# A change to a kernel

A Trainium2 kernel in Tile. Each change is traced through the code before it is run; then its result is given, and at the end why.

## The inputs

From the reference program:

~~~python
kernel_name = 'mk_flamingo_gated_d4_seqx_r8_a0c88b'
~~~

The reference program's inputs, by name, type and shape:

~~~text
x: float32 [8, 256, 128]
ctx_1024: float32 [8, 256, 128]
g_xattn: float32 [4]
g_ffn: float32 [4]
L0_xattn_random_features: float32 [8, 32]
L0_ffn_W_qkv: float32 [128, 384]
L0_ffn_b_qkv: float32 [384]
L0_ffn_W_gate: float32 [128, 8]
L0_ffn_b_gate: float32 [8]
L0_ffn_W_experts: float32 [8, 128, 128]
L0_ffn_b_experts: float32 [8, 128]
L1_xattn_Wq: float32 [128, 512]
L1_xattn_Wkv: float32 [128, 1024]
L1_xattn_Wout: float32 [512, 128]
L1_xattn_bout: float32 [128]
L1_ffn_w_router: float32 [128, 8]
L1_ffn_fc1_w: float32 [8, 128, 256]
L1_ffn_fc2_w: float32 [8, 128, 128]
L1_ffn_gate_w: float32 [128, 256]
L1_ffn_up_w: float32 [128, 256]
L1_ffn_down_w: float32 [256, 128]
L2_xattn_Wq: float32 [128, 128]
L2_xattn_bq: float32 [128]
L2_xattn_Wk: float32 [128, 128]
L2_xattn_bk: float32 [128]
L2_xattn_Wv: float32 [128, 128]
L2_xattn_bv: float32 [128]
L2_xattn_Wo: float32 [128, 128]
L2_xattn_bo: float32 [128]
L2_ffn_shared_w1: float32 [128, 512]
L2_ffn_shared_b1: float32 [512]
L2_ffn_shared_w2: float32 [512, 128]
L2_ffn_shared_b2: float32 [128]
L2_ffn_router_w: float32 [128, 8]
L2_ffn_router_b: float32 [8]
L2_ffn_exp_w1: float32 [8, 128, 512]
L2_ffn_exp_b1: float32 [8, 512]
L2_ffn_exp_w2: float32 [8, 512, 128]
L2_ffn_exp_b2: float32 [8, 128]
L3_xattn_Wq: float32 [128, 128]
L3_xattn_bq: float32 [128]
L3_xattn_Wk: float32 [128, 128]
L3_xattn_bk: float32 [128]
L3_xattn_Wv: float32 [128, 128]
L3_xattn_bv: float32 [128]
L3_xattn_Wo: float32 [128, 128]
L3_xattn_bo: float32 [128]
L3_ffn_sim_matrix: float32 [128, 16]
L3_ffn_gates: float32 [16]
L3_ffn_q_proj: float32 [16, 128, 128]
L3_ffn_k_proj: float32 [16, 128, 128]
L3_ffn_v_proj: float32 [16, 128, 128]
L3_ffn_o_proj: float32 [16, 128, 128]
~~~

## The kernel

This version passes the check below. Parts that the changes do not touch are left out, as marked.

~~~python
import math
from contextlib import ExitStack
import concourse.bass as bass
import concourse.tile as tile
from concourse import bass_isa, mybir
from concourse.masks import make_identity
from concourse._compat import with_exitstack
F32 = mybir.dt.float32
U32 = mybir.dt.uint32
AF = mybir.ActivationFunctionType
ALU = mybir.AluOpType
AX = mybir.AxisListType
P = 128
D = 128
B = 8
S = 256
NG = 4
NT = 4
W = NT * P
LN_EPS = 1e-5
LOWEST = -3.4028234663852886e38
PSUM = bass.MemoryType.PSUM
@with_exitstack
def gated_blocks_kernel(ctx: ExitStack, tc: tile.TileContext, a, out, sublayers=8):
    nc = tc.nc
    ctx.enter_context(nc.allow_non_contiguous_dma(reason="small biases"))
    const = ctx.enter_context(tc.tile_pool(name="const", bufs=1))
    wts = ctx.enter_context(tc.tile_pool(name="wts", bufs=1))
    act = ctx.enter_context(tc.tile_pool(name="act", bufs=2))
    small = ctx.enter_context(tc.tile_pool(name="small", bufs=4))
    psum = ctx.enter_context(tc.tile_pool(name="psum", bufs=2, space=PSUM))
    def cst(shape, name, dt=F32):
        return const.tile(shape, dt, tag=name, name=name)
    def wt(shape, name, tag=None):
        return wts.tile(shape, F32, tag=tag or name, name=name)
    def ps(tag):
        if tag in ("s", "t"):
            return pair()[:, 0:512]
        return psum.tile([P, 512], F32, tag=f"ps_{tag}", name=f"ps_{tag}")
    def pair():
        return psum.tile([P, 1024], F32, tag="ps_s", name="ps_s")
    def load(dst, src):
        nc.sync.dma_start(out=dst, in_=src)
    xs = []
    for g in range(NG):
        xg = cst([P, NT, D], f"x{g}")
        load(xg, a["x"].flatten_outer_dims()[g * W : (g + 1) * W, :].rearrange("(t p) d -> p t d", p=P))
        xs.append(xg)
    def big():
        return wts.tile([P, 8192], F32, tag="big", name="big")
    big0 = big()
    ctx_tok = big0[:, 0:2048].rearrange("p (n d) -> p n d", d=D)
    ctx_sq = big0[:, 2048:4096]
    for g in range(NG):
        load(
            ctx_tok[:, g * NT : (g + 1) * NT, :],
            a["ctx_1024"].flatten_outer_dims()[g * W : (g + 1) * W, :].rearrange("(t p) d -> p t d", p=P),
        )
    ident = cst([P, P], "ident")
    make_identity(nc, ident)
    ones_row = cst([1, P], "ones_row")
    nc.gpsimd.memset(ones_row, 1.0)
    ones_sq = cst([P, P], "ones_sq")
    nc.gpsimd.memset(ones_sq, 1.0)
    neg_half = cst([P, 16], "neg_half")
    nc.gpsimd.memset(neg_half, -0.5)
    keep = cst([P, P], "keep")
    nc.gpsimd.affine_select(
        out=keep, in_=ones_sq, pattern=[[1, P]], compare_op=ALU.is_ge, fill=0.0, base=0, channel_multiplier=-1
    )
    hmask = cst([P, 16], "hmask")
    nc.gpsimd.affine_select(
        out=hmask, in_=ones_sq[:, 0:16], pattern=[[-8, 16]], compare_op=ALU.is_ge, fill=0.0, base=0, channel_multiplier=1
    )
    nc.gpsimd.affine_select(
        out=hmask, in_=hmask, pattern=[[8, 16]], compare_op=ALU.is_ge, fill=0.0, base=7, channel_multiplier=-1
    )
    bmask = cst([P, 4, 9], "bmask")
    nc.gpsimd.affine_select(
        out=bmask.rearrange("p j d -> p (j d)"), in_=ones_sq[:, 0:36], pattern=[[-32, 4], [0, 9]],
        compare_op=ALU.is_ge, fill=0.0, base=0, channel_multiplier=1,
    )
    nc.gpsimd.affine_select(
        out=bmask.rearrange("p j d -> p (j d)"), in_=bmask.rearrange("p j d -> p (j d)"), pattern=[[32, 4], [0, 9]],
        compare_op=ALU.is_ge, fill=0.0, base=31, channel_multiplier=-1,
    )
    aug = cst([P, 1], "aug")
    aug4 = cst([P, 4], "aug4")
    nc.gpsimd.affine_select(
        out=aug4, in_=ones_sq[:, 0:4], pattern=[[-32, 4]], compare_op=ALU.is_equal, fill=0.0, base=-8, channel_multiplier=1
    )
    nc.vector.tensor_reduce(aug, aug4, AX.X, ALU.add)
    nmzs = [cst([P, 2, 4, 4, 32], f"nmz{i}") for i in range(2)]
    for nmz in nmzs:
        nc.gpsimd.memset(nmz, 0.0)
    iota_i = cst([P, 16], "iota_i", mybir.dt.int32)
    nc.gpsimd.iota(iota_i, pattern=[[1, 16]], base=0, channel_multiplier=0)
    iota = cst([P, 16], "iota")
    nc.gpsimd.tensor_copy(iota, iota_i)
    tgx = cst([P, 4], "tgx")
    tgf = cst([P, 4], "tgf")
    for t, n in ((tgx, "g_xattn"), (tgf, "g_ffn")):
        raw = small.tile([P, 4], F32, tag="graw", name="graw", bufs=2)
        load(raw, a[n].partition_broadcast(P))
        nc.scalar.activation(t, raw, AF.Tanh)
    def staged(src, rows, cols):
        t = act.tile([P, 384], F32, tag="stage", name="stage")
        load(t[0:rows, 0:cols], src)
        return t[0:rows, 0:cols]
    def padded(name, tag):
        t = wt([P, 16, 32], name, tag)
        nc.gpsimd.memset(t, 0.0)
        return t
    def padded_bias(src, name):
        t = wt([P, 4], name)
        nc.gpsimd.memset(t, 0.0)
        for r in range(4):
            load(t[32 * r : 32 * r + 8, :], src.rearrange("(c r d) -> r d c", r=4, d=8)[r])
        return t
    def bcast(src, name, n):
        t = wt([P, n], name)
        load(t, src.partition_broadcast(P))
        return t
    def row(src, name):
        t = wt([1, src.shape[0]], name)
        load(t, src.unsqueeze(0))
        return t
    dm_scale = 128.0 ** (-0.25)
# ... lines 129 to 133 left out
    nc.gpsimd.tensor_tensor(
        bd, hmask.unsqueeze(2).to_broadcast([P, 16, 32]), rf.unsqueeze(1).to_broadcast([P, 16, 32]), ALU.mult
    )
    hmask_n = wt([P, 16], "hmask_n")
    nc.vector.tensor_scalar_mul(hmask_n, hmask, -0.5 * dm_scale * dm_scale)
    bdh = wt([P, 16, 32], "bdh")
    nc.vector.tensor_copy(bdh, hmask_n.unsqueeze(2).to_broadcast([P, 16, 32]))
    bdf = bd.rearrange("p h m -> p (h m)")
    bdhf = bdh.rearrange("p h m -> p (h m)")
    def head_weights(wq, bq, wk, bk, wv, bv, n, tags):
        r = {}
        for w, b, k in ((wq, bq, "q"), (wk, bk, "k")):
            r["w" + k] = padded(f"w{k}{n}", tags[k])
            nc.gpsimd.tensor_copy(r["w" + k][:, :, 0:8], w.rearrange("p (h d) -> p h d", d=8))
            r["b" + k] = padded_bias(b, f"b{k}{n}")
        r["wv"] = wt([P, D], f"wv{n}")
        nc.gpsimd.tensor_copy(r["wv"], wv)
        r["bv"] = bcast(bv, f"bv{n}", D)
        return r
    def transposed(src):
        st = staged(src, P, D)
        pt = ps("m")
        nc.tensor.transpose(pt[:, 0:P], st, ident)
        t = act.tile([P, 384], F32, tag="stage", name="stage_t")
        nc.vector.tensor_copy(t[:, 0:P], pt[:, 0:P])
        return t[:, 0:P]
# ... lines 160 to 172 left out
    def layer_norm(g):
        xg = xs[g]
        st = small.tile([P, NT, 6], F32, tag="st", name="st", bufs=2)
        mv = small.tile([P, NT, 2], F32, tag="mv", name="mv", bufs=2)
# ... lines 177 to 179 left out
        ve = small.tile([P, NT], F32, tag="ve", name="ve")
        nc.vector.tensor_scalar_add(ve, mv[:, :, 1], LN_EPS)
        rstd = small.tile([P, NT], F32, tag="rstd", name="rstd")
        nc.gpsimd.tensor_tensor(rstd, ve, neg_half[:, 0:NT], ALU.pow)
        xn = act.tile([P, NT, D], F32, tag="xn", name="xn")
        pt = ps("m")
        for t in range(NT):
            nc.vector.tensor_scalar(
                xn[:, t, :], xg[:, t, :], mv[:, t, 0:1], rstd[:, t : t + 1], ALU.subtract, ALU.mult
            )
            nc.tensor.transpose(pt[:, t * P : (t + 1) * P], xn[:, t, :], ident)
        xnT = act.tile([P, W], F32, tag="xnT", name="xnT")
        nc.scalar.copy(xnT, pt)
        return xn, xnT
    def add_gated(g, t, src, gate):
        nc.vector.scalar_tensor_tensor(xs[g][:, t, :], src, gate, xs[g][:, t, :], ALU.mult, ALU.add)
    def heads_T(w, src, bias, scale, tag):
        dst = act.tile([P, 4, W], F32, tag=tag, name=tag)
        wf = w.rearrange("p h d -> p (h d)") if len(w.shape) == 3 else w
        for c in range(4):
            pp = ps("m")
            nc.tensor.matmul(pp, lhsT=wf[:, c * P : (c + 1) * P], rhs=src, start=True, stop=True)
            if bias is not None:
                nc.vector.tensor_scalar(dst[:, c, :], pp, bias[:, c : c + 1], scale, ALU.add, ALU.mult)
            elif scale != 1.0:
                nc.scalar.mul(dst[:, c, :], pp, scale)
            else:
                nc.scalar.copy(dst[:, c, :], pp)
        return dst
    def values16(w, srcT, bias, width=9):
        va = act.tile([P, 2, 16, width], F32, tag="va", name="va")
        if width > 9:
            nc.gpsimd.memset(va[:, :, :, 8:width], 0.0)
        nc.gpsimd.memset(va[:, :, :, 8:9], 1.0)
        pp = ps("m")
        for t in range(2):
# ... lines 216 to 218 left out
        for t in range(2):
            nc.vector.tensor_tensor(
                va[:, t, :, 0:8],
                pp[:, t * P : (t + 1) * P].rearrange("p (h d) -> p h d", d=8),
                bias.rearrange("p (h d) -> p h d", d=8),
                ALU.add,
            )
        return va
    def softmax_pair(sp, rounds):
        e = act.tile([P, 2, S], F32, tag="e", name="e", bufs=3)
        if not rounds:
            nm = small.tile([P, 2], F32, tag="nm", name="nm")
            nc.vector.tensor_reduce(nm, sp, AX.X, ALU.max, negate=True)
            for j in range(2):
                nc.scalar.activation(e[:, j, :], sp[:, j, :], AF.Exp, bias=nm[:, j : j + 1])
            return e
        s = act.tile([P, 2, S], F32, tag="s", name="s", bufs=2)
        nc.scalar.copy(s, sp)
        wk = act.tile([P, 2, S], F32, tag="wk", name="wk", bufs=2)
        nm = small.tile([P, 2], F32, tag="nm", name="nm")
        for j in range(2):
            for i in range(rounds):
                src = s if i == 0 else wk
                m8 = small.tile([P, 8], F32, tag="m8", name="m8")
                nc.vector.max(m8, src[:, j, :])
                if i == 0:
                    nc.gpsimd.tensor_scalar_mul(nm[:, j : j + 1], m8[:, 0:1], -1.0)
                    nc.scalar.activation(e[:, j, :], s[:, j, :], AF.Exp, bias=nm[:, j : j + 1])
                nc.vector.match_replace(wk[:, j, :], m8, src[:, j, :], LOWEST)
            nc.vector.scalar_tensor_tensor(
                e[:, j, :], wk[:, j, :], LOWEST, e[:, j, :], ALU.is_equal, ALU.mult
            )
        return e
    def transposed_pair(e, on_act):
        pt = ps("t").rearrange("p (j n q) -> p j n q", j=2, n=2)
        for j in range(2):
            for n in range(2):
                nc.tensor.transpose(pt[:, j, n, :], e[:, j, n * P : (n + 1) * P], ident)
        eT = act.tile([P, 2, 2, P], F32, tag="eT", name="eT", bufs=2)
        if on_act:
            nc.scalar.copy(eT, pt)
        else:
            nc.vector.tensor_copy(eT, pt)
        return eT
    def in_stages(items, *stages):
        held = {}
        n = len(items)
        for i in range(n + len(stages) - 1):
            for k, stage in enumerate(stages):
                if 0 <= i - k < n:
                    held[i - k] = stage(items[i - k], held.get(i - k))
            held.pop(i - len(stages) + 1, None)
    def attention(prepare, done, rows, dh, rounds):
        R = P // rows
        n_o = 4 * R if 4 * R * (dh + 1) <= 512 else 2 * R
        ready = {}
        live = {}
        def scores(it, _):
            g, bb, qc, cp, r = it
            if g not in ready:
# ... lines 279 to 291 left out
            return softmax_pair(sp, rounds)
        def turn(it, e):
            return transposed_pair(e, on_act=bool(rounds))
        def weigh(it, eT):
# ... lines 296 to 299 left out
            if r == 0 and cp == 0:
                live["o_sb"] = act.tile([P, 4 * R, dh], F32, tag="o_sb", name="o_sb")
# ... lines 302 to 313 left out
            if r == R - 1 and (cp == 1 or n_o < 4 * R):
                h0 = 0 if n_o == 4 * R else cp * n_o
                ov = o[:, 0 : n_o * (dh + 1)].rearrange("p (h d) -> p h d", d=dh + 1)
                rec = small.tile([P, 16], F32, tag="rec", name="rec")
# ... lines 318 to 331 left out
    def attention_T(prepare, done):
        n_b = 0
        for g in range(NG):
            qT, kT, vas = prepare(g)
            for bb in range(2):
                k0 = bb * S
                nmz = nmzs[n_b % 2]
                n_b += 1
                for qc in range(2):
                    q0 = k0 + qc * P
                    for cp in range(2):
                        for rp in range(2):
                            sp = pair().rearrange("p (r c k) -> p r c k", r=2, c=2)
                            for j in range(2):
                                for i in range(2):
                                    rs = slice(32 * (2 * rp + i), 32 * (2 * rp + i) + 32)
                                    nc.tensor.matmul(
                                        sp[:, i, j, :],
                                        lhsT=qT[rs, 2 * cp + j, q0 : q0 + P],
                                        rhs=kT[rs, 2 * cp + j, k0 : k0 + S],
                                        start=True,
                                        stop=True,
                                    )
                            nc.vector.tensor_reduce(
                                nmz[:, qc, 2 * cp : 2 * cp + 2, 2 * rp : 2 * rp + 2, 8].rearrange("p c r -> p r c"),
                                sp, AX.X, ALU.max, negate=True,
                            )
                pt = pair().rearrange("p (c q) -> p c q", c=4)
                for c in range(4):
                    for qc in range(2):
                        nc.tensor.transpose(
                            pt[:, c, qc * P : (qc + 1) * P], nmz[:, qc, c].rearrange("p r d -> p (r d)"), ident
                        )
                nc.vector.tensor_tensor(qT[:, :, k0 : k0 + S], qT[:, :, k0 : k0 + S], pt, ALU.add)
                oTs = []
                for cp in range(2):
                    o = ps("o").rearrange("p (c q) -> p c q", c=2)
                    for j in range(2):
                        c = 2 * cp + j
                        es = []
                        for rp in range(2):
                            sp = pair().rearrange("p (r n q) -> p r n q", r=2, n=2)
                            for n in range(2):
                                for i in range(2):
                                    rs = slice(32 * (2 * rp + i), 32 * (2 * rp + i) + 32)
                                    nc.tensor.matmul(
                                        sp[:, i, n, :],
                                        lhsT=kT[rs, c, k0 + n * P : k0 + (n + 1) * P],
                                        rhs=qT[rs, c, k0 : k0 + S],
                                        start=True,
                                        stop=True,
                                    )
                            e = act.tile([P, 2, 2, S], F32, tag="e", name="eT2", bufs=3)
                            nc.scalar.activation(e, sp, AF.Exp)
                            es.append(e)
                        for n in range(2):
                            for r in range(4):
                                nc.tensor.matmul(
                                    o[32 * r : 32 * r + 32, j, :],
                                    lhsT=vas[bb][:, n, 4 * c + r, :],
                                    rhs=es[r // 2][:, r % 2, n, :],
                                    start=(n == 0),
                                    stop=(n == 1),
                                )
                    oT = act.tile([P, 2, S], F32, tag="oT2", name="oT2", bufs=2)
                    nc.scalar.copy(oT, o)
                    oTs.append(oT)
                for qc in range(2):
                    pn = ps("m").rearrange("p (c r d) -> p c r d", c=4, r=4)
                    for c in range(4):
                        nc.tensor.transpose(
                            pn[:, c].rearrange("p r d -> p (r d)"), oTs[c // 2][:, c % 2, qc * P : (qc + 1) * P], ident
                        )
                    rec = small.tile([P, 4, 4], F32, tag="rec", name="rec")
                    nc.vector.reciprocal(rec, pn[:, :, :, 8])
                    o_sb = act.tile([P, 4, 4, 8], F32, tag="o_sb", name="o_sb")
                    nc.vector.tensor_tensor(
                        o_sb, pn[:, :, :, 0:8], rec.unsqueeze(3).to_broadcast([P, 4, 4, 8]), ALU.mult
                    )
                    done(g, 2 * bb + qc, o_sb.rearrange("p c r d -> p (c r d)"))
    def top2(lg, E):
        m8 = small.tile([P, NT, 8], F32, tag="r_m8", name="r_m8", bufs=2)
        ix = small.tile([P, NT, 8], U32, tag="r_ix", name="r_ix", bufs=2)
# ... lines 415 to 417 left out
        fx = small.tile([P, NT, 2], F32, tag="r_fx", name="r_fx", bufs=2)
        nc.vector.tensor_copy(fx, ix[:, :, 0:2])
        io = iota[:, 0:E].unsqueeze(1).to_broadcast([P, NT, E])
        one = small.tile([P, NT, E], F32, tag="r_one", name="r_one", bufs=2)
        sel = small.tile([P, NT, E], F32, tag="r_sel", name="r_sel", bufs=2)
        for k, t in ((0, one), (1, sel)):
            nc.vector.tensor_tensor(t, io, fx[:, :, k : k + 1].to_broadcast([P, NT, E]), ALU.is_equal)
        nc.vector.tensor_tensor(sel, sel, one, ALU.add)
        return sel, m8
    def per_token(v, E):
        return v.unsqueeze(2).to_broadcast([P, NT, E])
    def rt(name, E):
        return small.tile([P, NT, E], F32, tag=name, name=name, bufs=2)
    def router_logits(xnT, w, E):
        pl = ps("m")[:, 0 : NT * E].rearrange("p (t e) -> p t e", e=E)
        for t in range(NT):
            nc.tensor.matmul(pl[:, t, :], lhsT=xnT[:, t * P : (t + 1) * P], rhs=w, start=True, stop=True)
        return pl
    def exp_shifted(lg, mx, E):
        d = rt("r_d", E)
        nc.vector.tensor_tensor(d, lg, per_token(mx, E), ALU.subtract)
        ex = rt("r_ex", E)
        nc.scalar.activation(ex, d, AF.Exp)
        return ex
    def over_sum(ex, E, eps=0.0, of=None):
        sm = small.tile([P, NT], F32, tag="r_sm", name="r_sm", bufs=2)
        nc.vector.tensor_reduce(sm, ex if of is None else of, AX.X, ALU.add)
        if eps:
            nc.vector.tensor_scalar_add(sm, sm, eps)
        rc = small.tile([P, NT], F32, tag="r_rc", name="r_rc", bufs=2)
        nc.vector.reciprocal(rc, sm)
        w = rt("r_w", E)
        nc.vector.tensor_tensor(w, ex, per_token(rc, E), ALU.mult)
        return w
    def softmax_experts(lg, E):
        mx = small.tile([P, NT], F32, tag="r_mx", name="r_mx", bufs=2)
        nc.vector.tensor_reduce(mx, lg, AX.X, ALU.max)
        return over_sum(exp_shifted(lg, mx, E), E)
    def rows_of(w, E):
        pt = ps("m")
        for t in range(NT):
            nc.tensor.matmul(pt[0:E, t * P : (t + 1) * P], lhsT=w[:, t, :], rhs=ident, start=True, stop=True)
        wT = act.tile([16, W], F32, tag="wT", name="wT")
        nc.scalar.copy(wT[0:E, :], pt[0:E, :])
        return wT[0:E, :]
    def scaled_T(src, w, E):
        dst = act.tile([P, 16, P], F32, tag="xe", name="xe")
        for e0 in range(0, E, 4):
            dg = act.tile([P, 4, P], F32, tag="dg", name="dg", bufs=2)
            nc.gpsimd.tensor_tensor(
                dg,
                ident.unsqueeze(1).to_broadcast([P, 4, P]),
                w[:, e0 : e0 + 4].unsqueeze(2).to_broadcast([P, 4, P]),
                ALU.mult,
            )
            pp = ps("s")
# ... lines 474 to 477 left out
            else:
                nc.scalar.copy(ev, pp)
        return dst
    def out_proj(g, t, o_sb, chunks, w, bias, gate):
        pt = ps("t")
        for c in range(chunks):
            nc.tensor.transpose(pt[:, c * P : (c + 1) * P], o_sb[:, c * P : (c + 1) * P], ident)
        oT = act.tile([P, 512], F32, tag="oT", name="oT")
        nc.scalar.copy(oT[:, 0 : chunks * P], pt[:, 0 : chunks * P])
        po = ps("m")
        for c in range(chunks):
            nc.tensor.matmul(
                po[:, 0:D], lhsT=oT[:, c * P : (c + 1) * P], rhs=w[:, c, :], start=(c == 0), stop=False
            )
        nc.tensor.matmul(po[:, 0:D], lhsT=ones_row, rhs=bias, start=False, stop=True)
        add_gated(g, t, po[:, 0:D], gate)
    ctxT = cst([P, NG * W], "ctxT")
    hk = ps("o")
    for g in range(NG):
        pt = ps("t")
        for t in range(NT):
            nc.tensor.transpose(pt[:, t * P : (t + 1) * P], ctx_tok[:, g * NT + t, :], ident)
        sl = slice(g * W, (g + 1) * W)
        nc.vector.tensor_copy(ctxT[:, sl], pt)
        nc.scalar.activation(ctx_sq[:, sl], ctxT[:, sl], AF.Square)
        for t in range(NT):
            n = g * NT + t
            nc.tensor.matmul(
                hk[:, n * 16 : (n + 1) * 16], lhsT=ctx_sq[:, n * P : (n + 1) * P], rhs=hmask_n, start=True, stop=True
            )
    k_top = cst([P, 1], "k_top")
    nc.vector.tensor_reduce(k_top, hk[:, 0:256], AX.X, ALU.max)
    k_stab = cst([P, 1], "k_stab")
    nc.gpsimd.partition_all_reduce(k_stab, k_top, P, bass_isa.ReduceOp.max)
    nk_stab = cst([P, 1], "nk_stab")
    nc.vector.tensor_scalar_mul(nk_stab, k_stab, -1.0)
    K_EPS = 1e-4
    NC2 = 1.0 / 32.0
    def features(g):
        xn, xnT = layer_norm(g)
        sl = slice(g * W, (g + 1) * W)
        qf = act.tile([P, 4, W], F32, tag="qT", name="qf")
        kf = act.tile([P, 4, W], F32, tag="kT", name="kf")
        for c in range(4):
            cs = slice(c * P, (c + 1) * P)
            pq = ps("m")
            nc.tensor.matmul(pq, lhsT=bdf[:, cs], rhs=xnT, start=True, stop=True)
            nc.scalar.activation(qf[:, c, :], pq, AF.Exp)
            pk = ps("t")
            nc.tensor.matmul(pk, lhsT=bdf[:, cs], rhs=ctxT[:, sl], start=True, stop=False)
            nc.tensor.matmul(pk, lhsT=bdhf[:, cs], rhs=ctx_sq[:, sl], start=False, stop=True)
            nc.scalar.activation(kf[:, c, :], pk, AF.Exp, bias=nk_stab)
            nc.gpsimd.tensor_scalar(qf[:, c, :], qf[:, c, :], K_EPS, NC2, ALU.add, ALU.mult)
            nc.gpsimd.tensor_scalar(kf[:, c, :], kf[:, c, :], K_EPS, 1.0, ALU.add, ALU.mult)
        batches = []
        for bb in range(2):
            n0 = g * NT + 2 * bb
            va = act.tile([P, 2, 16, 9], F32, tag="va", name="va0")
            nc.gpsimd.memset(va[:, :, :, 8:9], 1.0)
            for t in range(2):
                nc.gpsimd.tensor_copy(
                    va[:, t, :, 0:8], ctx_tok[:, n0 + t, :].rearrange("p (h d) -> p h d", d=8)
                )
            pk = ps("m")
            ts = slice(n0 * P, (n0 + 1) * P)
            nc.tensor.matmul(pk, lhsT=ctxT[:, ts], rhs=bdf, start=True, stop=False)
            nc.tensor.matmul(pk, lhsT=ctx_sq[:, ts], rhs=bdhf, start=False, stop=True)
            kt = act.tile([P, 512], F32, tag="e", name="kt", bufs=3)
            nc.scalar.activation(kt, pk, AF.Exp, bias=nk_stab)
            nc.vector.tensor_scalar_add(kt, kt, K_EPS)
            pst = ps("t")
            for c in range(4):
                nc.tensor.matmul(
                    pst[:, c * 36 : (c + 1) * 36],
                    lhsT=kt[:, c * P : (c + 1) * P],
                    rhs=va[:, 0, 4 * c : 4 * c + 4, :].rearrange("p h d -> p (h d)"),
                    start=True,
                    stop=True,
                )
            state = act.tile([P, 4, 36], F32, tag="state", name="state")
            nc.vector.tensor_tensor(
                state,
                pst[:, 0:144].rearrange("p (c d) -> p c d", c=4),
                bmask.rearrange("p j d -> p (j d)").unsqueeze(1).to_broadcast([P, 4, 36]),
                ALU.mult,
            )
            batches.append((va, state))
        return qf, kf, batches
    feats = {}
    live0 = {}
    def masked_products(it, _):
        g, bb, qc, r = it
        if g not in feats:
            feats[g] = features(g)
        qf, kf, _ = feats[g]
        rs = slice(32 * r, 32 * r + 32)
        t = 2 * bb + qc
        tk = slice(t * P, (t + 1) * P)
        pa = ps("s").rearrange("p (c q) -> p c q", c=4)
        for c in range(4):
            nc.tensor.matmul(pa[:, c, :], lhsT=kf[rs, c, tk], rhs=qf[rs, c, tk], start=True, stop=True)
        at = act.tile([P, 4, P], F32, tag="eT", name="at", bufs=2)
        nc.vector.tensor_tensor(at, pa, keep.unsqueeze(1).to_broadcast([P, 4, P]), ALU.mult)
        return at
    def linear_out(it, at):
        g, bb, qc, r = it
        qf, _, batches = feats[g]
        va, state = batches[bb]
        t = 2 * bb + qc
        if r == 0:
            live0["o"] = ps("o")
        o = live0["o"]
        for c in range(4):
            h = 4 * c + r
            oh = o[:, h * 9 : (h + 1) * 9]
            if qc == 1:
                nc.tensor.matmul(
                    oh,
                    lhsT=qf[:, c, t * P : (t + 1) * P],
                    rhs=state[:, c, r * 9 : (r + 1) * 9],
                    start=True,
                    stop=False,
                )
            nc.tensor.matmul(oh, lhsT=at[:, c, :], rhs=va[:, qc, h, :], start=(qc == 0), stop=True)
        if r < 3:
            return
        ov = o[:, 0:144].rearrange("p (h d) -> p h d", d=9)
        den = small.tile([P, 16], F32, tag="den", name="den")
        nc.vector.tensor_copy(den, ov[:, :, 8])
        ext = small.tile([P, 16], F32, tag="ext", name="ext")
        nc.vector.tensor_single_scalar(ext, den, -1e-6, ALU.is_ge)
        nc.vector.scalar_tensor_tensor(ext, den, 1e-6, ext, ALU.is_le, ALU.mult)
        nc.vector.scalar_tensor_tensor(den, ext, 2e-6, den, ALU.mult, ALU.add)
        rec = small.tile([P, 16], F32, tag="rec", name="rec0")
        nc.vector.reciprocal(rec, den)
        o_sb = act.tile([P, 16, 8], F32, tag="o_sb", name="o_sb0")
        nc.vector.tensor_tensor(o_sb, ov[:, :, 0:8], rec.unsqueeze(2).to_broadcast([P, 16, 8]), ALU.mult)
        add_gated(g, t, o_sb.rearrange("p h d -> p (h d)"), tgx[:, 0:1])
    in_stages(
        [(g, bb, qc, r) for g in range(NG) for bb in range(2) for qc in range(2) for r in range(4)],
        masked_products,
        linear_out,
    )
    INV_SQRT8 = 1.0 / math.sqrt(8.0)
    def block0_ffn():
        wqkv = staged(a["L0_ffn_W_qkv"], P, 384)
        bqkv = a["L0_ffn_b_qkv"]
        hw = head_weights(
            wqkv[:, 0:128], bqkv[0:128], wqkv[:, 128:256], bqkv[128:256], wqkv[:, 256:384], bqkv[256:384], "0",
            {"q": "wq16", "k": "wk16"},
        )
        wg = wt([P, 8], "wg0")
        load(wg, a["L0_ffn_W_gate"])
        bg = bcast(a["L0_ffn_b_gate"], "bg0", 8)
        we = wt([P, 8, D], "we0")
        load(we, a["L0_ffn_W_experts"].rearrange("e d f -> d e f"))
        be = wt([8, D], "be0")
        load(be, a["L0_ffn_b_experts"])
        def prepare(g):
            xn, xnT = layer_norm(g)
            pl = router_logits(xnT, wg, 8)
            lg = rt("r_lg", 8)
            nc.vector.tensor_tensor(lg, pl, bg.unsqueeze(1).to_broadcast([P, NT, 8]), ALU.add)
            gate = softmax_experts(lg, 8)
            sel, _ = top2(gate, 8)
            comb = rt("r_comb", 8)
            nc.vector.tensor_tensor(comb, gate, sel, ALU.mult)
            cT = rows_of(comb, 8)
            for t in range(NT):
                xe = scaled_T(xn[:, t, :], comb[:, t, :], 8)
                po = ps("m")
                for e in range(8):
                    nc.tensor.matmul(po[:, 0:D], lhsT=xe[:, e, :], rhs=we[:, e, :], start=(e == 0), stop=False)
                nc.tensor.matmul(po[:, 0:D], lhsT=cT[:, t * P : (t + 1) * P], rhs=be, start=False, stop=True)
                add_gated(g, t, po[:, 0:D], tgf[:, 0:1])
            qT = heads_T(hw["wq"], xnT, hw["bq"], INV_SQRT8, "qT")
            kT = heads_T(hw["wk"], xnT, hw["bk"], 1.0, "kT")
            return qT, kT, [values16(hw["wv"], xnT[:, bb * S : (bb + 1) * S], hw["bv"], 32) for bb in range(2)]
        nc.vector.tensor_tensor(hw["bk"], hw["bk"], aug.to_broadcast([P, 4]), ALU.add)
        attention_T(prepare, lambda g, t, o: add_gated(g, t, o, tgf[:, 0:1]))
    def block1_xattn():
        wq = wt([P, 512], "wq1")
# ... lines 660 to 665 left out
        def prepare(g):
            xn, xnT = layer_norm(g)
            cT = ctxT[:, g * W : (g + 1) * W]
            qT = heads_T(wq, xnT, None, 0.125, "qT")
            kT = heads_T(wkv, cT, None, 1.0, "kT")
            vas = []
            for bb in range(2):
                va = act.tile([P, 2, 8, 65], F32, tag="va", name="va1")
                nc.gpsimd.memset(va[:, :, :, 64:65], 1.0)
                for n in range(2):
                    pv = ps("m")
                    t = 2 * bb + n
                    nc.tensor.matmul(
                        pv, lhsT=cT[:, t * P : (t + 1) * P], rhs=wkv[:, 512:1024], start=True, stop=True
                    )
                    nc.scalar.copy(va[:, n, :, 0:64], pv.rearrange("p (h d) -> p h d", d=64))
                vas.append(va)
            return qT, kT, vas
        attention(prepare, lambda g, t, o: out_proj(g, t, o, 4, wo, bo, tgx[:, 1:2]), 64, 64, 8)
    def block1_ffn():
        wr = wt([P, 8], "wr1")
# ... lines 687 to 697 left out
        def glu(xnT, wa, wb):
            pa, pb = ps("s"), ps("t")
            nc.tensor.matmul(pa, lhsT=wa, rhs=xnT, start=True, stop=True)
            nc.tensor.matmul(pb, lhsT=wb, rhs=xnT, start=True, stop=True)
            h = act.tile([P, W], F32, tag="e", name="h1", bufs=3)
            nc.scalar.activation(h, pa, AF.Silu)
            nc.vector.tensor_tensor(h, h, pb, ALU.mult)
            return h
        for g in range(NG):
            xn, xnT = layer_norm(g)
            pl = router_logits(xnT, wr, 8)
# ... lines 709 to 711 left out
            ex = exp_shifted(lg, m8[:, :, 0], 8)
            nc.vector.tensor_tensor(ex, ex, sel, ALU.mult)
            comb = over_sum(ex, 8)
            ct = rt("r_ct", 8)
            nc.vector.tensor_scalar_mul(ct, comb, tgf[:, 1:2])
            for e in range(9):
# ... lines 718 to 724 left out
                for t in range(NT):
                    tk = slice(t * P, (t + 1) * P)
                    for c, (h, w) in enumerate(zip(hs, ws)):
                        nc.tensor.matmul(
                            y[:, tk], lhsT=h[:, tk], rhs=w, start=(c == 0), stop=(c == len(hs) - 1)
                        )
                for t in range(NT):
                    gate = ct[:, t, e : e + 1] if e < 8 else tgf[:, 1:2]
                    add_gated(g, t, y[:, t * P : (t + 1) * P], gate)
    def context_attention(n, rounds, tags):
        hw = head_weights_t(f"L{n}_xattn", str(n), tags)
        wo = hw["wo"].unsqueeze(1)
        def prepare(g):
            xn, xnT = layer_norm(g)
            cT = ctxT[:, g * W : (g + 1) * W]
            qT = heads_T(hw["wq"], xnT, hw["bq"], INV_SQRT8, "qT")
            kT = heads_T(hw["wk"], cT, hw["bk"], 1.0, "kT")
            width = 9 if rounds else 32
            return qT, kT, [values16(hw["wv"], cT[:, bb * S : (bb + 1) * S], hw["bv"], width) for bb in range(2)]
        def done(g, t, o):
            out_proj(g, t, o, 1, wo, hw["bo"], tgx[:, n : n + 1])
        if rounds:
            attention(prepare, done, 32, 8, rounds)
        else:
            nc.vector.tensor_tensor(hw["bk"], hw["bk"], aug.to_broadcast([P, 4]), ALU.add)
            attention_T(prepare, done)
    def block2_ffn(wb):
# ... lines 752 to 766 left out
        pt = ps("m")
        nc.tensor.transpose(pt[:, 0:36], b1r, ident[0:36, 0:36])
        b1 = wt([P, 36], "b1")
        nc.vector.tensor_copy(b1, pt[:, 0:36])
        b2 = wt([9, D], "b2")
        load(b2[0:8, :], a["L2_ffn_exp_b2"])
        load(b2[8:9, :], a["L2_ffn_shared_b2"].unsqueeze(0))
        for g in range(NG):
            xn, xnT = layer_norm(g)
            pl = router_logits(xnT, wr, 8)
            lg = rt("r_lg", 8)
            nc.vector.tensor_tensor(lg, pl, br.unsqueeze(1).to_broadcast([P, NT, 8]), ALU.add)
            routing = softmax_experts(lg, 8)
            sel, _ = top2(routing, 8)
            nc.vector.tensor_tensor(sel, sel, routing, ALU.mult)
            comb = rt("r_comb", 9)
            nc.gpsimd.memset(comb[:, :, 8:9], 1.0)
# ... lines 784 to 788 left out
            for e in range(9):
                hT = act.tile([P, 4, W], F32, tag="qT" if e % 2 else "kT", name="hT")
                for c in range(4):
                    pp = ps("s")
                    wc = w1[:, e, c * P : (c + 1) * P] if e < 8 else sw1[:, c * P : (c + 1) * P]
                    nc.tensor.matmul(pp, lhsT=wc, rhs=xnT, start=True, stop=True)
                    nc.scalar.activation(hT[:, c, :], pp, AF.Gelu, bias=b1[:, 4 * e + c : 4 * e + c + 1])
                y = ps("o")
                for t in range(NT):
                    tk = slice(t * P, (t + 1) * P)
                    for c in range(4):
                        nc.tensor.matmul(
                            y[:, tk],
                            lhsT=hT[:, c, tk],
                            rhs=w2[:, e, c, :] if e < 8 else sw2[:, c, :],
                            start=(c == 0),
                            stop=(c == 3 and e < 8),
                        )
                    if e == 8:
                        nc.tensor.matmul(y[:, tk], lhsT=cT[:, tk], rhs=b2, start=False, stop=True)
                for t in range(NT):
                    add_gated(g, t, y[:, t * P : (t + 1) * P], ct[:, t, e : e + 1])
    def block3_ffn(wb):
        E = 16
# ... lines 813 to 825 left out
        pn = ps("m")
# ... lines 827 to 832 left out
        nc.scalar.activation(sg, sg, AF.Exp, scale=-1.0)
        nc.vector.tensor_scalar_add(sg, sg, 1.0)
        nc.vector.reciprocal(sg, sg)
        for g in range(NG):
            xn, xnT = layer_norm(g)
            ss = small.tile([P, NT], F32, tag="ss", name="ss", bufs=2)
            for t in range(NT):
                junk = act.tile([P, D], F32, tag="junk", name="junk")
                nc.scalar.activation(junk, xn[:, t, :], AF.Square, accum_out=ss[:, t : t + 1])
            nc.vector.tensor_scalar_max(ss, ss, 1e-24)
            xr = small.tile([P, NT], F32, tag="xr", name="xr", bufs=2)
# ... lines 844 to 849 left out
            idle = small.tile([P, NT], F32, tag="idle", name="idle", bufs=2)
# ... lines 851 to 854 left out
            gm = small.tile([P, NT], F32, tag="gm", name="gm", bufs=2)
# ... lines 856 to 860 left out
            qT = act.tile([P, W], F32, tag="qT", name="qT3")
            kT = act.tile([P, W], F32, tag="kT", name="kT3")
            va = act.tile([P, NT, D + 1], F32, tag="va", name="va3")
            nc.gpsimd.memset(va[:, :, D : D + 1], 1.0)
            for t in range(NT):
# ... lines 866 to 882 left out
                qk = act.tile([P, 256], F32, tag="oT", name="qk")
# ... lines 884 to 890 left out
            for bb in range(2):
# ... lines 892 to 905 left out
                rec = small.tile([P, 16], F32, tag="rec", name="rec3")
                nc.vector.reciprocal(rec[:, 0:2], o[:, :, D])
                o_sb = act.tile([P, 2, D], F32, tag="o_sb", name="o_sb4")
# ... lines 909 to 933 left out
_INS = [
# ... lines 935 to 944 left out
_OUTS = [((8, 256, 128), "float32")]
def kernel(**inputs):
# ... lines 947 to 953 left out
    for name in _INS:
        v = _np.ascontiguousarray(inputs[name])
        arrays[f"in_{name}_dram"] = v
        args[name] = nc.dram_tensor(f"in_{name}_dram", v.shape, _mybir.dt.from_np(v.dtype), kind="ExternalInput").ap()
    shape, dtype = _OUTS[0]
    out = nc.dram_tensor("out_0_dram", shape, _mybir.dt.from_np(_np.dtype(dtype)), kind="ExternalOutput").ap()
# ... lines 960 to 964 left out
~~~

## The check

Each version is built for the chip and then run in the instruction-level simulator with its race detector on. The run must end, and the outputs must be finite and agree with the reference within bounds. A version can fail by a data race, a semaphore race, a deadlock, NaN or inf, wrong values, a read of memory that it has not written, or a refusal by the build. The simulator fills memory that was never written with NaN and refuses most reads of bytes that still belong to an earlier tile. Tile gives a tile its slot at its first write; tiles of one tag take their slots in the order in which the code first writes them, while other ready work may be reordered; a deadlock over slots is found when the kernel is built.

## Change 1, to the kernel above

~~~diff
--- before.py
+++ after.py
@@ -74,15 +74,6 @@
     )
     nc.gpsimd.affine_select(
         out=hmask, in_=hmask, pattern=[[8, 16]], compare_op=ALU.is_ge, fill=0.0, base=7, channel_multiplier=-1
-    )
-    bmask = cst([P, 4, 9], "bmask")
-    nc.gpsimd.affine_select(
-        out=bmask.rearrange("p j d -> p (j d)"), in_=ones_sq[:, 0:36], pattern=[[-32, 4], [0, 9]],
-        compare_op=ALU.is_ge, fill=0.0, base=0, channel_multiplier=1,
-    )
-    nc.gpsimd.affine_select(
-        out=bmask.rearrange("p j d -> p (j d)"), in_=bmask.rearrange("p j d -> p (j d)"), pattern=[[32, 4], [0, 9]],
-        compare_op=ALU.is_ge, fill=0.0, base=31, channel_multiplier=-1,
     )
     aug = cst([P, 1], "aug")
     aug4 = cst([P, 4], "aug4")
@@ -523,100 +514,97 @@
             pq = ps("m")
             nc.tensor.matmul(pq, lhsT=bdf[:, cs], rhs=xnT, start=True, stop=True)
             nc.scalar.activation(qf[:, c, :], pq, AF.Exp)
-            pk = ps("t")
+            pk = ps("m")
             nc.tensor.matmul(pk, lhsT=bdf[:, cs], rhs=ctxT[:, sl], start=True, stop=False)
             nc.tensor.matmul(pk, lhsT=bdhf[:, cs], rhs=ctx_sq[:, sl], start=False, stop=True)
             nc.scalar.activation(kf[:, c, :], pk, AF.Exp, bias=nk_stab)
             nc.gpsimd.tensor_scalar(qf[:, c, :], qf[:, c, :], K_EPS, NC2, ALU.add, ALU.mult)
             nc.gpsimd.tensor_scalar(kf[:, c, :], kf[:, c, :], K_EPS, 1.0, ALU.add, ALU.mult)
-        batches = []
+        vas = []
         for bb in range(2):
             n0 = g * NT + 2 * bb
-            va = act.tile([P, 2, 16, 9], F32, tag="va", name="va0")
+            va = act.tile([P, 2, 16, 32], F32, tag="va", name="va0")
+            nc.gpsimd.memset(va[:, :, :, 8:32], 0.0)
             nc.gpsimd.memset(va[:, :, :, 8:9], 1.0)
             for t in range(2):
                 nc.gpsimd.tensor_copy(
                     va[:, t, :, 0:8], ctx_tok[:, n0 + t, :].rearrange("p (h d) -> p h d", d=8)
                 )
-            pk = ps("m")
-            ts = slice(n0 * P, (n0 + 1) * P)
-            nc.tensor.matmul(pk, lhsT=ctxT[:, ts], rhs=bdf, start=True, stop=False)
-            nc.tensor.matmul(pk, lhsT=ctx_sq[:, ts], rhs=bdhf, start=False, stop=True)
-            kt = act.tile([P, 512], F32, tag="e", name="kt", bufs=3)
-            nc.scalar.activation(kt, pk, AF.Exp, bias=nk_stab)
-            nc.vector.tensor_scalar_add(kt, kt, K_EPS)
-            pst = ps("t")
+            vas.append(va)
+        return qf, kf, vas
+    keep_4 = keep.unsqueeze(1).unsqueeze(1).to_broadcast([P, 2, 2, P])
+    def causal_weights(g, bb, c, rp, qf, kf):
+        k0 = bb * S
+        pa = pair().rearrange("p (r b q) -> p r b q", r=2, b=4)
+        for i in range(2):
+            rs = slice(32 * (2 * rp + i), 32 * (2 * rp + i) + 32)
+            nc.tensor.matmul(
+                pa[:, i, 0:2, :].rearrange("p b q -> p (b q)"),
+                lhsT=kf[rs, c, k0 : k0 + P],
+                rhs=qf[rs, c, k0 : k0 + S],
+                start=True,
+                stop=True,
+            )
+        for i in range(2):
+            rs = slice(32 * (2 * rp + i), 32 * (2 * rp + i) + 32)
+            nc.tensor.matmul(
+                pa[:, i, 2, :], lhsT=kf[rs, c, k0 + P : k0 + S], rhs=qf[rs, c, k0 + P : k0 + S], start=True, stop=True
+            )
+        at = act.tile([P, 2, 4, P], F32, tag="e", name="at", bufs=3)
+        nc.vector.tensor_tensor(at[:, :, 0:3:2, :], pa[:, :, 0:3:2, :], keep_4, ALU.mult)
+        nc.scalar.copy(at[:, :, 1, :], pa[:, :, 1, :])
+        return at
+    def causal_products(va, c, rp, at, o):
+        for n in range(2):
+            for i in range(2):
+                r = 2 * rp + i
+                nc.tensor.matmul(
+                    o[32 * r : 32 * r + 32, n * P : S],
+                    lhsT=va[:, n, 4 * c + r, :],
+                    rhs=at[:, i, 2 * n : 2 + n, :].rearrange("p b q -> p (b q)"),
+                    start=(n == 0),
+                    stop=(n == 1),
+                )
+    def linear_out(g, bb, oTs):
+        for qc in range(2):
+            t = 2 * bb + qc
+            pn = ps("m").rearrange("p (c r d) -> p c r d", c=4, r=4)
             for c in range(4):
-                nc.tensor.matmul(
-                    pst[:, c * 36 : (c + 1) * 36],
-                    lhsT=kt[:, c * P : (c + 1) * P],
-                    rhs=va[:, 0, 4 * c : 4 * c + 4, :].rearrange("p h d -> p (h d)"),
-                    start=True,
-                    stop=True,
+                nc.tensor.transpose(
+                    pn[:, c].rearrange("p r d -> p (r d)"), oTs[c // 2][:, c % 2, qc * P : (qc + 1) * P], ident
                 )
-            state = act.tile([P, 4, 36], F32, tag="state", name="state")
-            nc.vector.tensor_tensor(
-                state,
-                pst[:, 0:144].rearrange("p (c d) -> p c d", c=4),
-                bmask.rearrange("p j d -> p (j d)").unsqueeze(1).to_broadcast([P, 4, 36]),
-                ALU.mult,
-            )
-            batches.append((va, state))
-        return qf, kf, batches
+            den = small.tile([P, 4, 4], F32, tag="den", name="den")
+            nc.vector.tensor_copy(den, pn[:, :, :, 8])
+            ext = small.tile([P, 4, 4], F32, tag="ext", name="ext")
+            nc.vector.tensor_single_scalar(ext, den, -1e-6, ALU.is_ge)
+            nc.vector.scalar_tensor_tensor(ext, den, 1e-6, ext, ALU.is_le, ALU.mult)
+            nc.vector.scalar_tensor_tensor(den, ext, 2e-6, den, ALU.mult, ALU.add)
+            rec = small.tile([P, 4, 4], F32, tag="rec", name="rec0")
+            nc.vector.reciprocal(rec, den)
+            o_sb = act.tile([P, 4, 4, 8], F32, tag="o_sb", name="o_sb0")
+            nc.vector.tensor_tensor(o_sb, pn[:, :, :, 0:8], rec.unsqueeze(3).to_broadcast([P, 4, 4, 8]), ALU.mult)
+            add_gated(g, t, o_sb.rearrange("p c r d -> p (c r d)"), tgx[:, 0:1])
     feats = {}
-    live0 = {}
-    def masked_products(it, _):
-        g, bb, qc, r = it
+    outs = {}
+    def make(it, _):
+        g, bb, c, rp = it
         if g not in feats:
             feats[g] = features(g)
-        qf, kf, _ = feats[g]
-        rs = slice(32 * r, 32 * r + 32)
-        t = 2 * bb + qc
-        tk = slice(t * P, (t + 1) * P)
-        pa = ps("s").rearrange("p (c q) -> p c q", c=4)
-        for c in range(4):
-            nc.tensor.matmul(pa[:, c, :], lhsT=kf[rs, c, tk], rhs=qf[rs, c, tk], start=True, stop=True)
-        at = act.tile([P, 4, P], F32, tag="eT", name="at", bufs=2)
-        nc.vector.tensor_tensor(at, pa, keep.unsqueeze(1).to_broadcast([P, 4, P]), ALU.mult)
-        return at
-    def linear_out(it, at):
-        g, bb, qc, r = it
-        qf, _, batches = feats[g]
-        va, state = batches[bb]
-        t = 2 * bb + qc
-        if r == 0:
-            live0["o"] = ps("o")
-        o = live0["o"]
-        for c in range(4):
-            h = 4 * c + r
-            oh = o[:, h * 9 : (h + 1) * 9]
-            if qc == 1:
-                nc.tensor.matmul(
-                    oh,
-                    lhsT=qf[:, c, t * P : (t + 1) * P],
-                    rhs=state[:, c, r * 9 : (r + 1) * 9],
-                    start=True,
-                    stop=False,
-                )
-            nc.tensor.matmul(oh, lhsT=at[:, c, :], rhs=va[:, qc, h, :], start=(qc == 0), stop=True)
-        if r < 3:
-            return
-        ov = o[:, 0:144].rearrange("p (h d) -> p h d", d=9)
-        den = small.tile([P, 16], F32, tag="den", name="den")
-        nc.vector.tensor_copy(den, ov[:, :, 8])
-        ext = small.tile([P, 16], F32, tag="ext", name="ext")
-        nc.vector.tensor_single_scalar(ext, den, -1e-6, ALU.is_ge)
-        nc.vector.scalar_tensor_tensor(ext, den, 1e-6, ext, ALU.is_le, ALU.mult)
-        nc.vector.scalar_tensor_tensor(den, ext, 2e-6, den, ALU.mult, ALU.add)
-        rec = small.tile([P, 16], F32, tag="rec", name="rec0")
-        nc.vector.reciprocal(rec, den)
-        o_sb = act.tile([P, 16, 8], F32, tag="o_sb", name="o_sb0")
-        nc.vector.tensor_tensor(o_sb, ov[:, :, 0:8], rec.unsqueeze(2).to_broadcast([P, 16, 8]), ALU.mult)
-        add_gated(g, t, o_sb.rearrange("p h d -> p (h d)"), tgx[:, 0:1])
+        return causal_weights(g, bb, c, rp, *feats[g][0:2])
+    def weigh0(it, at):
+        g, bb, c, rp = it
+        if c % 2 == 0 and rp == 0:
+            outs["o"] = ps("o").rearrange("p (c q) -> p c q", c=2)
+            outs.setdefault((g, bb), [])
+        causal_products(feats[g][2][bb], c, rp, at, outs["o"][:, c % 2, :])
+        if c % 2 == 1 and rp == 1:
+            oT = act.tile([P, 2, S], F32, tag="oT2", name="oT2", bufs=2)
+            nc.scalar.copy(oT, outs["o"])
+            outs[(g, bb)].append(oT)
+            if c == 3:
+                linear_out(g, bb, outs[(g, bb)])
     in_stages(
-        [(g, bb, qc, r) for g in range(NG) for bb in range(2) for qc in range(2) for r in range(4)],
-        masked_products,
-        linear_out,
+        [(g, bb, c, rp) for g in range(NG) for bb in range(2) for c in range(4) for rp in range(2)], make, weigh0
     )
     INV_SQRT8 = 1.0 / math.sqrt(8.0)
     def block0_ffn():
~~~

### Trace

1. The hunks, in order.
- Hunk 1 removes `bmask` (pool `const`) and its two `affine_select`s.
- Hunk 2a: `pk` in `features` moves from `ps("t")` (tag `ps_s`) to `ps("m")` (tag `ps_m`).
- 2b: `va0` widens to [P,2,16,32], with two memsets; `kt`, `pst`, `state` go.
- 2c: new `keep_4`; `causal_weights` writes `pa = pair()` as [r=2, b=4, q=128] and `at` [P,2,4,P] in tag `e`.
- 2d: `causal_products` accumulates into `o[32r:32r+32, n*P:S]`.
- 2e: `linear_out` transposes `oTs` into `pn = ps("m")`; `den`, `ext`, `rec`, `o_sb` are reshaped.
- 2f: `make`/`weigh0` over 64 items (g, bb, c, rp); `ps("o")`, tag `oT2`.

2. Removed block. Among the printed lines `bmask` was read only by its own second `affine_select` and by the removed `state` product. The left-out lines are not shown. No explicit waits exist in the removed code; Tile derives them from tile accesses.

3. Space. PSUM: `ps_s` 2 banks × 2, `ps_m` 1 × 2, `ps_o` 1 × 2 = 8 banks, unchanged. SBUF tag `e`: `at` is 2·4·128·4 = 4096 B, equal to `eT2` [P,2,2,256] at 4096 B. Tag `va`: 2·16·32·4 = 4096 B, below `va1` at 2·8·65·4 = 4160 B. `oT2` has the shape already declared. `state` and `bmask` leave. No growth.

4. `pk` in `ps_m`. Each c writes `pq`, then `pk`. Each has one reader, `activation(qf...)` or `activation(kf...)`, which depends on nothing later. `pt` of `layer_norm` is freed by `scalar.copy(xnT, pt)` before `pq` needs `xnT`. Two slots rotate without a cycle.

5. `va0` contents. The memset of 8:32 to 0, then of 8:9 to 1, are overlapping writes on one tile, which Tile orders as write after write. The copies fill 0:8 for t = 0, 1. All 32 columns are written before `lhsT=va[:, n, 4*c + r, :]`, shape [128, 32].

6. `pa` layout. Index r steps 512 fp32, exactly one 2 KiB bank: i=0 is bank A, i=1 bank B. For rp=0, i=0: partitions 0:32, first matmul writes columns 0:256 (keys k0:k0+128, queries k0:k0+256); the second writes columns 256:384 (keys and queries k0+128:k0+256). For rp=1, i=1: partitions 96:128, same columns in bank B. Can two row tiles write one bank? The Trainium skill, "PSUM — Partial Sum Buffer", says different row tiles must not write one bank at once. Here each bank receives only `rs` of its own i, and each item takes a fresh `pair()`. The second `start=True` clears bits but not data, so columns 0:256 keep their values.

7. The reads of `pa`. `pa[:, :, 0:3:2, :]` selects b = 0, 2, both written; `pa[:, :, 1, :]` is written; b=3 is never read. The vector op has one PSUM input, with `keep_4` in SBUF, and three free dims [2,2,128]. VectorE and ScalarE both read banks A and B; the same page counts read against read as a collision. Both touch one tile, and Tile serializes same-bank accesses of two engines within a tensor, so they take turns.

8. Values of `at`. `keep[p, j]` is 1 where j − p ≥ 0, p the key and j the query: causal on the diagonal blocks b=0 and b=2. b=1 (keys of chunk 0, queries of chunk 1) is unmasked. That is the term the old `state` path gave: `qf` against the sum of `kt`·`va[:, 0]`, with `kt` the same exp plus `K_EPS` as `kf`. Head h = 4c + r occupies partitions 32r:32r+32 of chunk c, since `bdf` is (h m) with m = 32.

9. `rhs` slices. n=0: `at[:, i, 0:2, :]`, 256 columns, into `o[.., 0:256]`. n=1: `2n : 2+n` = 2:3, 128 columns, into `o[.., 128:256]`. Shapes agree, and `at[:, :, 3, :]`, never written, is never read. `va[:, 0]` pairs with chunk-0 keys, `va[:, 1]` with chunk-1 keys.

10. Accumulation in `o`. One bank holds c%2=0 at columns 0:256 and c%2=1 at 256:512. Does one group's start clear another open group? By the Trainium skill, "PSUM — Partial Sum Buffer", a first matmul clears bits over the bank only on the quadrants it writes, and matmuls complete in program order. Item (c=0, rp=0): n=0,i=0 starts quadrant 0; n=0,i=1 starts quadrant 1; n=1 adds onto columns 128:256 in each, where bits are set. Item (0,1) does quadrants 2, 3. Item (1,0) starts quadrant 0 again at columns 256:512, after c=0's group there has ended; its data stays. All these matmuls use K=128 rows, so they are column tiles. The `stop` covers only 128:256 of a group begun on 0:256; the page says the last flag has no effect on hardware, but a stricter group record is not visible here. Before `scalar.copy(oT, outs["o"])` all four quadrants × 512 columns are written.

11. Slots across `in_stages`. Step i runs `make(i)`, then `weigh0(i-1)`. Tag `e`: at most two or three `at` live, bufs 3. Tag `ps_s`: each `pa` is freed by its two evacuations. The group boundary is step 16: `make(1,0,0,0)` calls `features(1)` before `weigh0(0,1,3,1)`. `qf`, `kf` of g=1 take the second slots of `qT`, `kT`. Tag `va` (bufs 2) holds va(0,0) and va(0,1). va(1,0) takes the slot of va(0,0), last read at step 8. va(1,1) needs va(0,1)'s slot, whose last readers are written later in the code.

12. Is that a deadlock? `causal_products(0,1,3,1)` needs `at` of item 15, va(0,1) and the `o` tile first written at item 12; none depends on va(1,1), whose first reader is item 24. It is ready work and frees the slot. Then `linear_out(0,1)` needs `pn` in `ps_m` behind the tiles of `features(1)`, which depend on `xs[1]`, `ctxT`, `ctx_sq` and free `qT`/`kT` slots, not on `va`. At step 32, `qf` of g=2 waits for readers in items 0–15, long done. Step 48 repeats the pattern. No cycle forms.

13. `oT2` (bufs 2): two per (g, bb), both read by `linear_out` before the next pair is written in code order. `ps_o`: one tile per two c, freed by its copy.

14. `linear_out`. `oTs[c//2][:, c%2, qc*P:...]` is [128 (r, d32), 128 queries]; its transpose fills `pn[:, c]`, 128 columns, and four c fill the bank. `pn[..., 8]` is the ones column, the denominator; 0:8 the numerators. `(c r d)` gives column 8(4c+r)+d, the old `(h d)` order. `add_gated` writes `xs[g][:, t]` after `layer_norm(g)` has read it. `den`, `ext` are contiguous [P,4,4] and written before they are read.

15. Weighing. No certain fault appears. The riskiest new access is the partial accumulation into `o[32r:32r+32, 128:256]`, closed by `start=(n == 0)` acting on one quadrant per r. Next come the dual read of `pa` and the late release of va(g,1), closed in steps 7 and 12. The forecast is a pass.

Verdict before the run: it passes the check (chance of passing: 77 in 100).

### Result

The version passed the check. It also gave the right result on a Trainium2 chip.

## Why change 1 passed

A near version failed with a data race:

~~~text
PsumBankConflict: PSUM bank conflict (core 0): PE WRITE(ps_s_269) and the earlier PE WRITE(ps_s_269) both use PSUM bank 2, partitions 0-31, and nothing orders them: the earlier instruction is PE instruction #49 and engine PE is only synchronized with PE instructions through #45. PSUM collision: two Tensor Engine matmuls from different row tiles (stationary operands at SBUF partitions 0 and 32, tiling mode 32x128) write the same PSUM bank quadrant (partitions 0-127 and 0-127) without ordering. The PE array runs different row tiles of one tiling mode concurrently; on trn2 this is NRT error 1004 (PSUM_COLLISION) at 4 or more fp32 columns per matmul and silently wrong sums at 1-2 columns.
[cut]
~~~

From that version to this one (the hunks that bear on the fault; one other is left out):

~~~diff
--- before.py
+++ after.py
@@ -533,35 +533,34 @@
             vas.append(va)
         return qf, kf, vas
-    keep_4 = keep.unsqueeze(1).to_broadcast([P, 4, P])
-    def causal_weights(g, bb, c, qf, kf):
+    keep_4 = keep.unsqueeze(1).unsqueeze(1).to_broadcast([P, 2, 2, P])
+    def causal_weights(g, bb, c, rp, qf, kf):
         k0 = bb * S
-        pa = pair().rearrange("p (r q) -> p r q", r=4)
-        pb = ps("m").rearrange("p (r q) -> p r q", r=4)
-        for r in range(4):
-            rs = slice(32 * r, 32 * r + 32)
+        pa = pair().rearrange("p (r b q) -> p r b q", r=2, b=4)
+        for i in range(2):
+            rs = slice(32 * (2 * rp + i), 32 * (2 * rp + i) + 32)
             nc.tensor.matmul(
-                pa[:, r, :], lhsT=kf[rs, c, k0 : k0 + P], rhs=qf[rs, c, k0 : k0 + S], start=True, stop=True
+                pa[:, i, 0:2, :].rearrange("p b q -> p (b q)"),
+                lhsT=kf[rs, c, k0 : k0 + P],
+                rhs=qf[rs, c, k0 : k0 + S],
+                start=True,
+                stop=True,
             )
-        for r in range(4):
-            rs = slice(32 * r, 32 * r + 32)
+        for i in range(2):
+            rs = slice(32 * (2 * rp + i), 32 * (2 * rp + i) + 32)
             nc.tensor.matmul(
-                pb[:, r, :], lhsT=kf[rs, c, k0 + P : k0 + S], rhs=qf[rs, c, k0 + P : k0 + S], start=True, stop=True
+                pa[:, i, 2, :], lhsT=kf[rs, c, k0 + P : k0 + S], rhs=qf[rs, c, k0 + P : k0 + S], start=True, stop=True
             )
-        at = act.tile([P, 3, 4, P], F32, tag="xe", name="at")
-        nc.vector.tensor_tensor(at[:, 0], pa[:, :, 0:P], keep_4, ALU.mult)
-        nc.scalar.copy(at[:, 1], pa[:, :, P:S])
-        nc.vector.tensor_tensor(at[:, 2], pb, keep_4, ALU.mult)
+        at = act.tile([P, 2, 4, P], F32, tag="e", name="at", bufs=3)
+        nc.vector.tensor_tensor(at[:, :, 0:3:2, :], pa[:, :, 0:3:2, :], keep_4, ALU.mult)
+        nc.scalar.copy(at[:, :, 1, :], pa[:, :, 1, :])
         return at
-    def causal_products(va, c, at, o):
-        for r in range(4):
-            nc.tensor.matmul(
-                o[32 * r : 32 * r + 32, 0:P], lhsT=va[:, 0, 4 * c + r, :], rhs=at[:, 0, r, :], start=True, stop=True
-            )
-        for blk, n in ((1, 0), (2, 1)):
-            for r in range(4):
+    def causal_products(va, c, rp, at, o):
+        for n in range(2):
+            for i in range(2):
+                r = 2 * rp + i
                 nc.tensor.matmul(
-                    o[32 * r : 32 * r + 32, P:S],
+                    o[32 * r : 32 * r + 32, n * P : S],
                     lhsT=va[:, n, 4 * c + r, :],
-                    rhs=at[:, blk, r, :],
+                    rhs=at[:, i, 2 * n : 2 + n, :].rearrange("p b q -> p (b q)"),
                     start=(n == 0),
                     stop=(n == 1),
~~~

The exposed place is the score matmuls in `causal_weights`. Their stationary operand `kf[rs, c, ...]` spans 32 partitions, so each `rs` is a separate row tile, while every output covers partitions 0-127.

The deciding rule comes from the Trainium skill, "PSUM — Partial Sum Buffer", and the message repeats it: different row tiles must not write one bank at once. Tile gives two TensorE instructions queue order only.

The line that keeps it right is `pair().rearrange("p (r b q) -> p r b q", r=2, b=4)`. Index r steps 4·128 = 512 fp32, one bank. Both writes to `pa[:, i]` use the same `rs`, at columns 0:256 and 256:384.

The near version had `pair().rearrange("p (r q) -> p r q", r=4)`, a step of 256 fp32. Then r=0 and r=1 share the first bank. The message names two PE writes to `ps_s_269` in bank 2, with stationary operands at partitions 0 and 32, which fits that pair. Its `pb = ps("m")` put four row tiles in one bank; likely the same fault, not run separately.

The matmuls into `o[32 * r : 32 * r + 32, n * P : S]` do share a bank. They contract over all 128 partitions and write different quadrants, so they are column tiles, which the same page allows.

The trace in hindsight. Step 6 decided it: one bank per i, one `rs` per bank, the rule the near version broke. Step 15 left it out when ranking the risks.

The counts of steps 11 and 12 hold: va(0,0) is last read by item 7, at step 8, and `qf` of g=2 takes the slot read by items 0–15.

The pass settles step 10's doubt about `stop` covering only 128:256, and the late `va` release of steps 11-12. Step 2 rested on left-out lines for `bmask`.

To carry over. When matmuls with 32-partition stationary slices are repacked into a PSUM tile, compute the column step per slice in fp32 and check that no quadrant of a 512-column bank receives writes from two different row tiles of one tiling mode without ordering; Tile gives those TensorE writes queue order only.
